# A change to a kernel

A Trainium2 kernel in Tile. Each change is traced through the code before it is run; then its result is given, and at the end why.

## The inputs

The reference program's inputs, by name, type and shape:

~~~text
x: float32 [3327, 64]
adj: float32 [3327, 3327]
L0_gnn_W1: float32 [64, 64]
L0_gnn_wih1: float32 [192, 64]
L0_gnn_whh1: float32 [192, 64]
L0_gnn_bih1: float32 [192]
L0_gnn_bhh1: float32 [192]
L0_gnn_W2: float32 [64, 64]
L0_gnn_wih2: float32 [192, 64]
L0_gnn_whh2: float32 [192, 64]
L0_gnn_bih2: float32 [192]
L0_gnn_bhh2: float32 [192]
L1_gnn_weight: float32 [64, 64]
L1_gnn_bias: float32 [64]
L2_gnn_W0: float32 [64, 64]
L2_gnn_b0: float32 [64]
L2_gnn_W1: float32 [64, 64]
L2_gnn_b1: float32 [64]
L2_gnn_W2: float32 [64, 64]
L2_gnn_b2: float32 [64]
L3_gnn_W: float32 [2, 128, 64]
~~~

## The kernel

This version passes the check below.

~~~python
from collections import deque
from contextlib import ExitStack
import concourse.bass as bass
import concourse.tile as tile
from concourse import mybir
from concourse.masks import make_identity
from concourse._compat import with_exitstack
F32 = mybir.dt.float32
BF16 = mybir.dt.bfloat16
I16 = mybir.dt.int16
AF = mybir.ActivationFunctionType
ALU = mybir.AluOpType
AX = mybir.AxisListType
N, D = 3327, 64
P = 128
NB = 13
NQ = 2 * NB
HALF = NB * P
NP = 2 * HALF
CH = [(0, 3), (3, 6), (6, 9), (9, 13)]
NC = len(CH)
CWM = 512
GROUPS = [(0, 1), (2, 3)]
GWM = 7 * P
EPS = 1e-5
TWO7 = float(2 ** 7)
TWO27 = float(2 ** 27)
CAP = 100.0
W1, IH1, HH1, W2, IH2, HH2 = 0, 1, 4, 7, 8, 11
WL1, WL2, WL3 = 14, 15, 18
NW = 22
NW_FIRST = 7
BI1, BH1, BI2, BH2, BL1 = 0, 3, 6, 9, 12
NBIAS = 13
PLAIN, RANKED, SQUARED = range(3)
KIND = [PLAIN, PLAIN, RANKED, SQUARED, SQUARED, SQUARED, PLAIN, PLAIN]
NBUF = 19
PREPARE = {PLAIN: 8, RANKED: 16, SQUARED: 8}
EXPAND = 2
LATER = 4
STREAM_US = 0.86
def chunk_of(b):
    return next(c for c, (b0, b1) in enumerate(CH) if b0 <= b < b1)
def sources_of(*chunks):
    return [s * NB + b for c in chunks for s in range(2) for b in range(*CH[c])]
@with_exitstack
def kernel_body(
    ctx: ExitStack,
    tc: tile.TileContext,
    x: bass.AP,
    adjT: bass.AP,
    weights: bass.AP,
    bias_cols: bass.AP,
    bias_rows: bass.AP,
    out: bass.AP,
):
    nc = tc.nc
    const = ctx.enter_context(tc.tile_pool(name="const", bufs=1))
    feat = ctx.enter_context(tc.tile_pool(name="feat", bufs=2))
    work = ctx.enter_context(tc.tile_pool(name="work", bufs=6))
    psum = ctx.enter_context(tc.tile_pool(name="psum", bufs=1, space=bass.MemoryType.PSUM))
    ET = mybir.EngineType
    ctx.enter_context(tc.manual_schedule(engines={ET.PE, ET.DVE, ET.Activation, ET.Pool, ET.SP}))
    xs = const.tile([P, NB, 2, D], F32, name="xs")
    for g0, g1 in (CH[0], (CH[0][1], NB)):
        nc.sync.dma_start(out=xs[:, g0:g1], in_=x[:, g0:g1])
    slots = [const.tile([P, 2, GWM], F32, name=f"adj{i}") for i in range(NBUF)]
    packed = slots[-1].rearrange("p s w -> p (s w)")[:, :NW * D].rearrange("p (w f) -> p w f", f=D)
    for h in range(2):
        nc.sync.dma_start(out=packed[h * D:(h + 1) * D], in_=weights)
    mhalf = const.tile([P, 8], F32, name="mhalf")
    nc.gpsimd.memset(mhalf, -0.5)
    bd = const.tile([P, NW, P], F32, name="bd")
    nc.gpsimd.memset(bd, 0.0)
    bcol = const.tile([P, NBIAS], F32, name="bcol")
    nc.scalar.dma_start(out=bcol[0:D], in_=bias_cols)
    nc.scalar.dma_start(out=bcol[D:P], in_=bias_cols)
    brow = const.tile([P, 4, D], F32, name="brow")
    nc.scalar.dma_start(
        out=brow[:, 0:3],
        in_=bass.AP(tensor=bias_rows.tensor, offset=bias_rows.offset, ap=[[0, P], [D, 3], [1, D]]),
    )
    ident = const.tile([P, P], F32, name="ident")
    make_identity(nc, ident)
    rest = const.tile([P, P], BF16, name="rest")
    tri = const.tile([P, P], BF16, name="tri")
    bitsb = const.tile([P, 1], F32, name="bitsb")
    bsum = const.tile([P, 2, 2], F32, name="bsum")
    def more_constants():
        for h in range(2):
            hs = slice(h * D, (h + 1) * D)
            nc.vector.tensor_copy(bd[hs, :, hs], packed[hs])
        ones = work.tile([P, P], BF16, name="t2")
        nc.gpsimd.memset(ones, 1.0)
        nc.gpsimd.affine_select(out=tri, in_=ones, pattern=[[-1, P]], compare_op=ALU.is_gt, fill=0.0,
                                base=0, channel_multiplier=1)
        nc.gpsimd.affine_select(out=tri, in_=tri, pattern=[[-1, P]], compare_op=ALU.not_equal, fill=-128.0,
                                base=0, channel_multiplier=1)
        nc.gpsimd.tensor_tensor(rest, ones, tri, ALU.subtract)
        nc.gpsimd.memset(bitsb, (CAP - 128.0) * TWO7)
        wide = work.tile([P, P], F32, name="t2")
        nc.gpsimd.memset(wide, 0.0)
        for i, (bi, bh) in enumerate(((BI1, BH1), (BI2, BH2))):
            nc.vector.tensor_add(bsum[:, i], bcol[:, bi:bi + 2], bcol[:, bh:bh + 2])
        nc.vector.tensor_scalar(wide[0:D], wide[0:D], bcol[0:D, BL1:BL1 + 1], None, op0=ALU.add)
        yield 3.0
        i, ps = take()
        mm(ps[:, :D], wide, ident[:, :D])
        nc.vector.tensor_copy(brow[:, 3], ps[:, :D])
        give(i)
        for wt, ih in ((W1, IH1), (W2, IH2)):
            yield 1.0
            i, ps = take()
            mm(ps[:, :P], bd[:, wt, :], ident)
            tr = work.tile([P, P], F32, name="t2")
            nc.scalar.copy(tr, ps[:, :P])
            give(i)
            yield 1.0
            i, ps = take()
            mm(ps[:, :3 * P], tr, bd[:, ih:ih + 3, :].rearrange("p g f -> p (g f)"))
            nc.vector.tensor_copy(bd[:, ih:ih + 3, :].rearrange("p g f -> p (g f)"), ps[:, :3 * P])
            give(i)
    def blocks(c):
        return CH[c][1] - CH[c][0]
    def width(c):
        return blocks(c) * P
    def mm(out, lhsT, rhs, start=True, stop=True, unchecked=False):
        for h in range(2):
            hs = slice(h * D, (h + 1) * D)
            nc.tensor.matmul(out[hs], lhsT[:, hs], rhs, start=start, stop=stop, skip_group_check=unchecked)
    pairs = [psum.tile([P, 2, CWM], F32, name=f"bank{i}") for i in range(4)]
    idle_sums, idle_temps = deque(range(4)), deque(range(4, 8))
    counting = []
    def bank(i):
        return pairs[i // 2][:, i % 2]
    def take(sums=False):
        pool = idle_sums if sums or counting else idle_temps
        for c in list(tasks):
            if not pool and c not in running:
                advance(c)
        i = pool.popleft()
        return i, bank(i)
    def give(i):
        (idle_sums if i < 4 else idle_temps).append(i)
    def nodes(c):
        return feat.tile([P, blocks(c), 2, D], F32, name=f"y{c}")
    def features(c):
        return feat.tile([P, width(c)], F32, name=f"hT{c}")
    def flat(t):
        return t.rearrange("p b s d -> p b (s d)")
    def groups(t):
        return t.rearrange("p b s d -> p (b s) d")
    def xchunk(c):
        return xs[:, CH[c][0]:CH[c][1]]
    def view(ps, c):
        return ps[:, :width(c)].rearrange("p (b f) -> p b f", f=P)
    tasks = {}
    running = set()
    def advance(c):
        running.add(c)
        try:
            tasks[c][1] = next(tasks[c][0])
        except StopIteration:
            del tasks[c]
        running.discard(c)
    def begin(c, task):
        finish(c)
        tasks[c] = [task, 0.0]
        advance(c)
    def finish(c):
        while c in tasks:
            advance(c)
    def spend(us):
        for c in list(tasks):
            if c in tasks and c not in running:
                tasks[c][1] -= us
                if tasks[c][1] <= 0:
                    advance(c)
    y = [[None] * NC for _ in range(8)]
    after = [None] * 8
    sums = {}
    dead = deque(range(NBUF))
    class Tile:
        def __init__(self, q, g, in_place):
            self.q, self.g, self.in_place, self.uses = q, g, in_place, 0
            self.b0 = CH[GROUPS[g][0]][0]
            self.w = sum(width(c) for c in GROUPS[g])
            self.slot = self.mask = self.before = None
            self.squares = set()
        def cols(self, c):
            w0 = (CH[c][0] - self.b0) * P
            return slice(w0, w0 + width(c))
        def load(self):
            self.slot = dead.popleft()
            w0 = self.b0 * P
            nc.sync.dma_start(out=slots[self.slot][:, :, :self.w],
                              in_=adjT[self.q * P:(self.q + 1) * P, :].rearrange(
                                  "p (s w) -> p s w", s=2)[:, :, w0:w0 + self.w])
        def view(self, *c):
            return slots[self.slot][:, :, self.cols(*c) if c else slice(0, self.w)]
        def used(self):
            self.uses -= 1
            if self.uses == 0:
                dead.append(self.slot)
    spare = []
    class Mask:
        def __init__(self, w):
            if not spare:
                i = dead.popleft()
                spare.extend([(i, 1), (i, 0)])
            self.at = spare.pop()
            i, h = self.at
            both = slots[i].bitcast(BF16).rearrange("p s w -> p (s w)")
            self.view = both[:, h * 2 * GWM:h * 2 * GWM + 2 * w].rearrange("p (s w) -> p s w", s=2)
        def free(self):
            i, h = self.at
            if (i, 1 - h) in spare:
                spare.remove((i, 1 - h))
                dead.append(i)
            else:
                spare.append(self.at)
    def square(sq, v, turn):
        if turn % 3:
            nc.scalar.activation(sq, v, AF.Square)
        else:
            nc.vector.tensor_tensor(sq, v, v, ALU.mult)
    newest = {}
    def prepare(k, c, t):
        if t.slot is None:
            t.load()
        if KIND[k] == RANKED and t.mask is None:
            t.mask, t.before = Mask(t.w), newest.get(t.g)
            nc.vector.tensor_scalar(t.mask.view, t.view(), 0.0, None, op0=ALU.not_equal)
            t.used()
            newest[t.g] = t.mask
        if KIND[k] == SQUARED and t.in_place and c not in t.squares:
            t.squares.add(c)
            square(t.view(c), t.view(c), t.q + c)
    def expand(k, c, t):
        w = width(c)
        if KIND[k] == PLAIN or t.in_place:
            return t.view(c)
        wide = work.tile([P, 2, CWM], I16 if KIND[k] == RANKED else F32, name="w4", bufs=4)[:, :, :w]
        if KIND[k] == SQUARED:
            square(wide, t.view(c), t.q + c)
            return wide
        if not counting:
            while len(idle_temps) < 4:
                advance(next(iter(tasks)))
            counting.append(True)
        a, b = GROUPS[t.g]
        pair = pairs[2 if c == a else 3]
        for s in range(2):
            if t.before is not None:
                mm(pair[:, s, :w], rest, t.before.view[:, s, t.cols(c)], start=False, unchecked=True)
            mm(pair[:, s, :w], tri, t.mask.view[:, s, t.cols(c)], start=t.before is None, unchecked=True)
        spend(STREAM_US * w / CWM)
        nc.scalar.activation(wide, pair[:, :, :w], AF.Relu, bias=bitsb, scale=-TWO7)
        if c == b:
            if t.before is not None:
                t.before.free()
            if t.q == 0:
                t.mask.free()
                if t.g == 1:
                    counting.clear()
        return wide.bitcast(BF16)
    def propagate(k, c, t, rhs, first, last):
        w = width(c)
        s, b = divmod(t.q, NB)
        cs = chunk_of(b)
        if y[k][cs] is None:
            finish(cs)
        if first:
            sums[k, c] = take(sums=True)
        acc = sums[k, c][1]
        terms = y[k][cs] if KIND[k] == RANKED else [y[k][cs]]
        for n, yk in enumerate(terms):
            yq = yk[:, b - CH[cs][0], s, :]
            for h in range(2):
                nc.tensor.matmul(acc[h * D:(h + 1) * D, :w], yq, rhs[:, h, :], start=first and n == 0,
                                 stop=last and n == len(terms) - 1)
        if KIND[k] != RANKED:
            t.used()
        spend(STREAM_US * w / CWM * (0.75 if KIND[k] == RANKED else 1.0))
        if last:
            begin(c, after[k](c, sums.pop((k, c))))
            if KIND[k] == RANKED and (t.g, c) == (1, NC - 1):
                dead.extend(parts.values())
    units = []
    def put(k, c, t):
        units.append((k, c, t))
        if KIND[k] != RANKED or c == GROUPS[t.g][0]:
            t.uses += 1
    def alone(g, k, order, sweep):
        tiles = [Tile(q, g, KIND[k] == SQUARED) for q in order]
        for t in tiles[:NQ - sweep]:
            for c in GROUPS[g]:
                put(k, c, t)
        for c in GROUPS[g]:
            for t in tiles[NQ - sweep:]:
                put(k, c, t)
    def joint(g, k, sweep):
        a, b = GROUPS[g]
        in_place = KIND[k] == KIND[k + 1] == SQUARED
        waiting = deque()
        def second():
            t = waiting.popleft()
            for c in (a, b):
                put(k + 1, c, t)
        for q in sources_of(*GROUPS[1 - g]):
            t = Tile(q, g, in_place)
            for c in (a, b):
                put(k, c, t)
            waiting.append(t)
            if len(waiting) > LATER:
                second()
        own = [[Tile(q, g, in_place) for q in sources_of(c)] for c in (a, b)]
        both = own[0] + own[1]
        for t in both[:-sweep]:
            for c in (a, b):
                put(k, c, t)
        for c in (a, b):
            for t in both[-sweep:]:
                put(k, c, t)
        while waiting:
            second()
        for t in own[0]:
            for c in (a, b):
                put(k + 1, c, t)
        for c in (a, b):
            for t in own[1]:
                put(k + 1, c, t)
    def run():
        count = {}
        prepared, expanded = 0, deque()
        for i, (k, c, t) in enumerate(units):
            while prepared < len(units) and prepared < i + PREPARE[KIND[units[prepared][0]]]:
                prepare(*units[prepared])
                prepared += 1
            while len(expanded) < min(EXPAND + 1, len(units) - i):
                expanded.append(expand(*units[i + len(expanded)]))
            n = count[k, c] = count.get((k, c), 0) + 1
            propagate(k, c, t, expanded.popleft(), n == 1, n == NQ)
    def evacuate(acc, c):
        m = work.tile([P, CWM], F32, name="t2")[:, :width(c)]
        if c % 2:
            nc.scalar.copy(m, acc[1][:, :width(c)])
        else:
            nc.vector.tensor_copy(m, acc[1][:, :width(c)])
        give(acc[0])
        return m
    def dense_to_nodes(terms, c):
        i, ps = take()
        v = view(ps, c)
        for b in range(blocks(c)):
            for t, (ft, w) in enumerate(terms):
                mm(v[:, b, :], ft[:, b * P:(b + 1) * P], bd[:, w, :],
                   start=(t == 0), stop=(t == len(terms) - 1))
        return i, v
    def transpose_to_nodes(ft, c):
        i, ps = take()
        v = view(ps, c)
        for b in range(blocks(c)):
            mm(v[:, b, :], ft[:, b * P:(b + 1) * P], ident)
        return i, v
    def transpose_to_features(h, c):
        i, ps = take()
        for b in range(blocks(c)):
            mm(ps[:, b * P:(b + 1) * P], h[:, b].rearrange("p s d -> p (s d)"), ident)
        ft = features(c)
        nc.scalar.copy(ft, ps[:, :width(c)])
        give(i)
        return ft
    def layernorm_relu(h, c, scale=None, pace=1.0):
        n = 2 * blocks(c)
        v = groups(xchunk(c))
        st = work.tile([P, 4, 8], F32, name="st", bufs=4)
        xc = work.tile([P, 8, D], F32, name="t2")
        nc.vector.tensor_reduce(st[:, 0, :n], v, AX.X, ALU.add)
        nc.vector.tensor_scalar(st[:, 1, :n], st[:, 0, :n], 1.0 / D, None, op0=ALU.mult)
        nc.vector.tensor_tensor(xc[:, :n], v, st[:, 1, :n, None].to_broadcast([P, n, D]), ALU.subtract)
        yield 1.5 * pace
        sq = work.tile([P, 8, D], F32, name="t2")
        nc.vector.tensor_tensor(sq[:, :n], xc[:, :n], xc[:, :n], ALU.mult)
        nc.vector.tensor_reduce(st[:, 2, :n], sq[:, :n], AX.X, ALU.add)
        nc.vector.tensor_scalar(st[:, 2, :n], st[:, 2, :n], 1.0 / D, EPS, op0=ALU.mult, op1=ALU.add)
        nc.gpsimd.tensor_tensor(st[:, 3, :n], st[:, 2, :n], mhalf[:, :n], ALU.pow)
        yield 2.5 * pace
        if scale is not None:
            nc.vector.tensor_scalar(st[:, 3, :n], st[:, 3, :n], scale, None, op0=ALU.mult)
        nc.vector.scalar_tensor_tensor(groups(h), xc[:, :n], 0.0, st[:, 3, :n, None].to_broadcast([P, n, D]),
                                       op0=ALU.max, op1=ALU.mult)
    def residual(v, c):
        nc.vector.tensor_tensor(flat(xchunk(c)), flat(xchunk(c)), v[1], ALU.add)
        give(v[0])
    def add_row(c, i):
        n = 2 * blocks(c)
        nc.gpsimd.tensor_tensor(groups(xchunk(c)), groups(xchunk(c)),
                                brow[:, i:i + 1, :].to_broadcast([P, n, D]), ALU.add)
    def gru(acc, c, hT, ih, hh, bi, bh, cell):
        w = width(c)
        m = evacuate(acc, c)
        yield 0.8
        rz = work.tile([P, 2, CWM], F32, name="w4", bufs=4)
        r, z = rz[:, 0, :w], rz[:, 1, :w]
        for g, gate in enumerate((r, z)):
            i, ps = take()
            mm(ps[:, :w], bd[:, hh + g, :], hT, stop=False)
            mm(ps[:, :w], bd[:, ih + g, :], m, start=False)
            nc.scalar.activation(gate, ps[:, :w], AF.Sigmoid, bias=bsum[:, cell, g:g + 1])
            give(i)
        pn = take(), take()
        for (_, ps), wt, ft in zip(pn, (hh + 2, ih + 2), (hT, m)):
            mm(ps[:, :w], bd[:, wt, :], ft)
        yield 1.0
        nt = work.tile([P, 2, CWM], F32, name="w4", bufs=4)
        t, n = nt[:, 0, :w], nt[:, 1, :w]
        nc.vector.scalar_tensor_tensor(t, pn[0][1][:, :w], bcol[:, bh + 2:bh + 3], r, op0=ALU.add, op1=ALU.mult)
        nc.vector.tensor_tensor(t, t, pn[1][1][:, :w], ALU.add)
        for i, _ in pn:
            give(i)
        nc.scalar.activation(n, t, AF.Tanh, bias=bcol[:, bi + 2:bi + 3])
        yield 1.3
        nc.vector.tensor_tensor(r, hT, n, ALU.subtract)
        nc.vector.tensor_tensor(r, r, z, ALU.mult)
        nc.vector.tensor_tensor(r, r, n, ALU.add)
        o = features(c)
        nc.vector.tensor_scalar(o, r, 0.0, None, op0=ALU.max)
        yield 2.4
        return o
    parts = {}
    def in_three(h, c):
        g = c // 2
        if g not in parts:
            parts[g] = dead.popleft()
        n = blocks(c) * 2 * D
        first = 3 * 2 * D * blocks(GROUPS[g][0]) if c == GROUPS[g][1] else 0
        room = slots[parts[g]].bitcast(BF16).rearrange("p s w -> p (s w)")
        terms = [room[:, first + i * n:first + (i + 1) * n] for i in range(3)]
        hf = h.rearrange("p b s d -> p (b s d)")
        for i in range(2):
            yield 0.8
            nc.scalar.copy(terms[i], hf)
            yield 0.8
            nc.vector.tensor_tensor(terms[2] if i else hf, hf, terms[i], ALU.subtract)
        return [t.rearrange("p (b s d) -> p b s d", s=2, d=D) for t in terms]
    hT = [None] * NC
    def before_0(c):
        h = nodes(c)
        yield from layernorm_relu(h, c)
        y[0][c] = h
        yield 1.0
        hT[c] = transpose_to_features(h, c)
    def after_0(c, acc):
        hT[c] = yield from gru(acc, c, hT[c], IH1, HH1, BI1, BH1, 0)
        i, v = transpose_to_nodes(hT[c], c)
        yield 0.8
        yk = nodes(c)
        nc.vector.tensor_copy(flat(yk), v)
        give(i)
        y[1][c] = yk
    def after_1(c, acc):
        h2T = yield from gru(acc, c, hT[c], IH2, HH2, BI2, BH2, 1)
        v = transpose_to_nodes(h2T, c)
        yield 0.8
        residual(v, c)
        yk = nodes(c)
        yield from layernorm_relu(yk, c, TWO27, pace=1.5)
        add_row(c, 3)
        y[2][c] = yield from in_three(yk, c)
    def after_2(c, acc):
        m = evacuate(acc, c)
        yield 0.8
        v = dense_to_nodes([(m, WL1)], c)
        yield 0.8
        residual(v, c)
        yk = nodes(c)
        yield from layernorm_relu(yk, c, pace=6.0 if c in GROUPS[0] else 1.0)
        add_row(c, 2)
        y[3][c] = yk
    def after_hop(k):
        def done(c, acc):
            m = evacuate(acc, c)
            yield 0.8
            v = dense_to_nodes([(m, WL2 + k - 3)], c)
            yield 0.8
            yk = nodes(c)
            n = 2 * blocks(c)
            nc.vector.tensor_tensor(groups(yk), v[1].rearrange("p b (s d) -> p (b s) d", d=D),
                                    brow[:, k - 3:k - 2, :].to_broadcast([P, n, D]), ALU.add)
            give(v[0])
            y[k + 1][c] = yk
        return done
    def after_5(c, acc):
        m = evacuate(acc, c)
        yield 0.8
        v = dense_to_nodes([(m, WL2 + 2)], c)
        yield 0.8
        residual(v, c)
        yk = nodes(c)
        yield from layernorm_relu(yk, c)
        y[6][c] = yk
        yield 0.8
        hT[c] = transpose_to_features(yk, c)
    def after_6(c, acc):
        m = evacuate(acc, c)
        yield 0.8
        v = dense_to_nodes([(hT[c], WL3 + 1), (m, WL3)], c)
        yk = nodes(c)
        nc.scalar.activation(flat(yk), v[1], AF.Tanh)
        give(v[0])
        y[7][c] = yk
        yield 1.2
        hT[c] = transpose_to_features(yk, c)
    def after_7(c, acc):
        m = evacuate(acc, c)
        yield 0.8
        v = dense_to_nodes([(hT[c], WL3 + 3), (m, WL3 + 2)], c)
        t = nodes(c)
        nc.scalar.activation(flat(t), v[1], AF.Tanh)
        give(v[0])
        yield 0.8
        nc.vector.tensor_tensor(flat(xchunk(c)), flat(xchunk(c)), flat(t), ALU.add)
        g0, g1 = CH[c]
        nc.scalar.dma_start(out=out[:, g0:g1], in_=xs[:, g0:g1])
    after[:] = [after_0, after_1, after_2, after_hop(3), after_hop(4), after_5, after_6, after_7]
    ascending = sources_of(*range(NC))
    descending = list(range(NQ))[::-1]
    alone(0, 0, ascending, sweep=2)
    joint(1, 0, sweep=3)
    alone(0, 1, ascending, sweep=6)
    alone(0, 2, descending, sweep=0)
    alone(1, 2, descending, sweep=0)
    alone(1, 3, ascending, sweep=6)
    joint(0, 3, sweep=8)
    joint(1, 4, sweep=8)
    joint(0, 5, sweep=8)
    joint(1, 6, sweep=8)
    alone(0, 7, ascending, sweep=6)
    for c in (0, 0, 1, 0, 1, 2, 1, 2, 3, 2, 3, 3):
        if c in tasks:
            advance(c)
        else:
            begin(c, before_0(c))
    begin(NC, more_constants())
    run()
    for c in list(tasks):
        finish(c)
def kernel(**inputs):
    import numpy as np
    import concourse.bacc as bacc
    from concourse.bass_utils import run_bass_kernel_spmd
    a = {k: np.asarray(v) for k, v in inputs.items()}
    xp = np.zeros((NP, D), a["x"].dtype)
    xp[:N] = a["x"]
    adjT = np.zeros((NP, NP), a["adj"].dtype)
    adjT[:N, :N] = a["adj"].T
    def gates(w):
        return [w[g * D:(g + 1) * D].T for g in range(3)]
    mats = [a["L0_gnn_W1"], *gates(a["L0_gnn_wih1"]), *gates(a["L0_gnn_whh1"]),
            a["L0_gnn_W2"], *gates(a["L0_gnn_wih2"]), *gates(a["L0_gnn_whh2"]),
            a["L1_gnn_weight"], a["L2_gnn_W0"].T, a["L2_gnn_W1"].T, a["L2_gnn_W2"].T,
            a["L3_gnn_W"][0, :D], a["L3_gnn_W"][0, D:], a["L3_gnn_W"][1, :D], a["L3_gnn_W"][1, D:]]
    cols = [a["L0_gnn_bih1"].reshape(3, D), a["L0_gnn_bhh1"].reshape(3, D),
            a["L0_gnn_bih2"].reshape(3, D), a["L0_gnn_bhh2"].reshape(3, D), a["L1_gnn_bias"][None]]
    arrays = {
        "in_x": np.ascontiguousarray(xp.reshape(2, NB, P, D).transpose(2, 1, 0, 3)),
        "in_adjT": adjT,
        "in_weights": np.ascontiguousarray(np.stack(mats, axis=1)),
        "in_bias_cols": np.ascontiguousarray(np.concatenate(cols, axis=0).T),
        "in_bias_rows": np.stack([a["L2_gnn_b0"], a["L2_gnn_b1"], a["L2_gnn_b2"]]),
    }
    nc = bacc.Bacc("TRN2", target_bir_lowering=False, num_devices=1)
    args = [nc.dram_tensor(k, v.shape, mybir.dt.from_np(v.dtype), kind="ExternalInput").ap()
            for k, v in arrays.items()]
    args.append(nc.dram_tensor("out_0", (P, NB, 2, D), F32, kind="ExternalOutput").ap())
    with tile.TileContext(nc) as tc:
        kernel_body(tc, *args)
    r = run_bass_kernel_spmd(nc, [arrays], core_ids=[0])
    got = r.results[0]["out_0"]
    return np.ascontiguousarray(got.transpose(2, 1, 0, 3).reshape(NP, D)[:N])
~~~

## The check

Each version is built for the chip and then run in the instruction-level simulator with its race detector on. The run must end, and the outputs must be finite and agree with the reference within bounds. A version can fail by a data race, a semaphore race, a deadlock, NaN or inf, wrong values, a read of memory that it has not written, or a refusal by the build. The simulator fills memory that was never written with NaN and refuses most reads of bytes that still belong to an earlier tile. Tile gives a tile its slot at its first write; tiles of one tag take their slots in the order in which the code first writes them, while other ready work may be reordered; a deadlock over slots is found when the kernel is built. The race detector takes semaphore waits and drains, with what follows from them, as order. Queue order serves between TensorE's matmuls and transposes, except in the row-tile case below; on another engine it does not order a compute instruction's write after an earlier compute instruction's read, whatever the distance. It also counts as data races, when nothing orders them, two engines on one PSUM bank and 32-partition quadrant, reads included; two matmuls from different row tiles of one tiling mode into one bank and quadrant; and two Pool instructions in which different Q7 cores both read or both write the same 16 partitions, the cores being counted from each operand's start partition. A wait on an engine's compute instruction covers its earlier compute instructions. Most reads of SBUF or PSUM bytes last written under another tensor's name are refused, padding included.

## Change 1, to the kernel above

~~~diff
--- before.py
+++ after.py
@@ -26,6 +26,7 @@
 TWO7 = float(2 ** 7)
 TWO27 = float(2 ** 27)
 CAP = 100.0
+BITS = (CAP - 128.0) * TWO7
 W1, IH1, HH1, W2, IH2, HH2 = 0, 1, 4, 7, 8, 11
 WL1, WL2, WL3 = 14, 15, 18
 NW = 22
@@ -34,10 +35,13 @@
 NBIAS = 13
 PLAIN, RANKED, SQUARED = range(3)
 KIND = [PLAIN, PLAIN, RANKED, SQUARED, SQUARED, SQUARED, PLAIN, PLAIN]
+COUNT = -1
 NBUF = 19
-PREPARE = {PLAIN: 8, RANKED: 16, SQUARED: 8}
+LOAD = 16
+PREPARE = {COUNT: 6, PLAIN: 6, RANKED: 12, SQUARED: 6}
 EXPAND = 2
-LATER = 4
+RESERVE = 3
+SPECIAL = None
 STREAM_US = 0.86
 def chunk_of(b):
     return next(c for c, (b0, b1) in enumerate(CH) if b0 <= b < b1)
@@ -82,22 +86,32 @@
     )
     ident = const.tile([P, P], F32, name="ident")
     make_identity(nc, ident)
-    rest = const.tile([P, P], BF16, name="rest")
     tri = const.tile([P, P], BF16, name="tri")
+    behind = const.tile([P, NQ - 1 + D], BF16, name="behind")
     bitsb = const.tile([P, 1], F32, name="bitsb")
+    totals = [const.tile([P, sum(CH[c][1] - CH[c][0] for c in g) * P], BF16, name=f"totals{i}")
+              for i, g in enumerate(GROUPS)]
+    lastw = [const.tile([P, sum(CH[c][1] - CH[c][0] for c in g) * P], I16, name=f"lastw{i}")
+             for i, g in enumerate(GROUPS)]
+    lasty = const.tile([P, 2, 3, D], BF16, name="lasty")
     bsum = const.tile([P, 2, 2], F32, name="bsum")
+    nc.gpsimd.memset(behind, 0.0)
+    nc.gpsimd.memset(behind[:, 0:NQ], 1.0)
+    nc.gpsimd.affine_select(out=behind[:, NQ - 1:NQ], in_=behind[:, NQ - 1:NQ], pattern=[[0, 1]],
+                            compare_op=ALU.is_gt, fill=0.0, base=2 - P, channel_multiplier=1)
     def more_constants():
         for h in range(2):
             hs = slice(h * D, (h + 1) * D)
             nc.vector.tensor_copy(bd[hs, :, hs], packed[hs])
-        ones = work.tile([P, P], BF16, name="t2")
-        nc.gpsimd.memset(ones, 1.0)
-        nc.gpsimd.affine_select(out=tri, in_=ones, pattern=[[-1, P]], compare_op=ALU.is_gt, fill=0.0,
+        full = work.tile([P, P], BF16, name="t2")
+        nc.gpsimd.memset(full, -TWO7)
+        nc.gpsimd.affine_select(out=tri, in_=full, pattern=[[-1, P]], compare_op=ALU.is_gt, fill=0.0,
                                 base=0, channel_multiplier=1)
-        nc.gpsimd.affine_select(out=tri, in_=tri, pattern=[[-1, P]], compare_op=ALU.not_equal, fill=-128.0,
+        nc.gpsimd.affine_select(out=tri, in_=tri, pattern=[[-1, P]], compare_op=ALU.not_equal, fill=TWO7 * TWO7,
                                 base=0, channel_multiplier=1)
-        nc.gpsimd.tensor_tensor(rest, ones, tri, ALU.subtract)
-        nc.gpsimd.memset(bitsb, (CAP - 128.0) * TWO7)
+        nc.gpsimd.memset(tri[:, P - 1:P], 0.0)
+        nc.gpsimd.memset(bitsb, BITS)
+        nc.gpsimd.memset(lasty, 0.0)
         wide = work.tile([P, P], F32, name="t2")
         nc.gpsimd.memset(wide, 0.0)
         for i, (bi, bh) in enumerate(((BI1, BH1), (BI2, BH2))):
@@ -124,28 +138,26 @@
         return CH[c][1] - CH[c][0]
     def width(c):
         return blocks(c) * P
-    def mm(out, lhsT, rhs, start=True, stop=True, unchecked=False):
+    def mm(out, lhsT, rhs, start=True, stop=True):
         for h in range(2):
             hs = slice(h * D, (h + 1) * D)
-            nc.tensor.matmul(out[hs], lhsT[:, hs], rhs, start=start, stop=stop, skip_group_check=unchecked)
-    pairs = [psum.tile([P, 2, CWM], F32, name=f"bank{i}") for i in range(4)]
+            nc.tensor.matmul(out[hs], lhsT[:, hs], rhs, start=start, stop=stop)
     idle_sums, idle_temps = deque(range(4)), deque(range(4, 8))
-    counting = []
-    def bank(i):
-        return pairs[i // 2][:, i % 2]
+    banks = [psum.tile([P, CWM], F32, name=f"sum{i}") for i in range(4)]
+    banks += [psum.tile([P, CWM], F32, name=f"temp{i}") for i in range(4)]
     def take(sums=False):
-        pool = idle_sums if sums or counting else idle_temps
+        pool = idle_sums if sums else idle_temps
         for c in list(tasks):
             if not pool and c not in running:
                 advance(c)
         i = pool.popleft()
-        return i, bank(i)
+        return i, banks[i]
     def give(i):
         (idle_sums if i < 4 else idle_temps).append(i)
     def nodes(c):
         return feat.tile([P, blocks(c), 2, D], F32, name=f"y{c}")
     def features(c):
-        return feat.tile([P, width(c)], F32, name=f"hT{c}")
+        return feat.tile([P, width(c)], F32, name=f"hT{c}", bufs=1)
     def flat(t):
         return t.rearrange("p b s d -> p b (s d)")
     def groups(t):
@@ -170,6 +182,9 @@
     def finish(c):
         while c in tasks:
             advance(c)
+    def later_task(us, task):
+        yield us
+        yield from task
     def spend(us):
         for c in list(tasks):
             if c in tasks and c not in running:
@@ -185,7 +200,7 @@
             self.q, self.g, self.in_place, self.uses = q, g, in_place, 0
             self.b0 = CH[GROUPS[g][0]][0]
             self.w = sum(width(c) for c in GROUPS[g])
-            self.slot = self.mask = self.before = None
+            self.slot = self.mask = None
             self.squares = set()
         def cols(self, c):
             w0 = (CH[c][0] - self.b0) * P
@@ -224,123 +239,226 @@
             nc.scalar.activation(sq, v, AF.Square)
         else:
             nc.vector.tensor_tensor(sq, v, v, ALU.mult)
-    newest = {}
     def prepare(k, c, t):
-        if t.slot is None:
-            t.load()
-        if KIND[k] == RANKED and t.mask is None:
-            t.mask, t.before = Mask(t.w), newest.get(t.g)
-            nc.vector.tensor_scalar(t.mask.view, t.view(), 0.0, None, op0=ALU.not_equal)
+        if t is SPECIAL:
+            return
+        kind = KIND[k] if k != COUNT else COUNT
+        if kind in (RANKED, COUNT) and t.mask is None:
+            t.mask = Mask(t.w)
+            rows = P - 1 if kind == RANKED else P
+            nc.vector.tensor_scalar(t.mask.view[:rows], t.view()[:rows], 0.0, None, op0=ALU.not_equal)
             t.used()
-            newest[t.g] = t.mask
-        if KIND[k] == SQUARED and t.in_place and c not in t.squares:
+            if kind == RANKED:
+                for ch in GROUPS[t.g]:
+                    finish(("count", ch))
+                for s in range(2):
+                    nc.gpsimd.dma_start(out=t.mask.view[P - 1:P, s, :],
+                                        in_=totals[t.g][s * D + t.q:s * D + t.q + 1, :])
+        if kind == SQUARED and t.in_place and c not in t.squares:
             t.squares.add(c)
             square(t.view(c), t.view(c), t.q + c)
     def expand(k, c, t):
+        if k == COUNT:
+            return None
         w = width(c)
-        if KIND[k] == PLAIN or t.in_place:
+        if t is SPECIAL:
+            g = c // 2
+            w0 = (CH[c][0] - CH[GROUPS[g][0]][0]) * P
+            return lastw[g][:, w0:w0 + w].bitcast(BF16)
+        if KIND[k] == PLAIN or (KIND[k] == SQUARED and t.in_place):
             return t.view(c)
         wide = work.tile([P, 2, CWM], I16 if KIND[k] == RANKED else F32, name="w4", bufs=4)[:, :, :w]
         if KIND[k] == SQUARED:
             square(wide, t.view(c), t.q + c)
             return wide
-        if not counting:
-            while len(idle_temps) < 4:
-                advance(next(iter(tasks)))
-            counting.append(True)
-        a, b = GROUPS[t.g]
-        pair = pairs[2 if c == a else 3]
         for s in range(2):
-            if t.before is not None:
-                mm(pair[:, s, :w], rest, t.before.view[:, s, t.cols(c)], start=False, unchecked=True)
-            mm(pair[:, s, :w], tri, t.mask.view[:, s, t.cols(c)], start=t.before is None, unchecked=True)
-        spend(STREAM_US * w / CWM)
-        nc.scalar.activation(wide, pair[:, :, :w], AF.Relu, bias=bitsb, scale=-TWO7)
-        if c == b:
-            if t.before is not None:
-                t.before.free()
-            if t.q == 0:
-                t.mask.free()
-                if t.g == 1:
-                    counting.clear()
+            i, ps = take()
+            mm(ps[:, :w], tri, t.mask.view[:, s, t.cols(c)])
+            if s:
+                nc.vector.tensor_scalar(wide[:, s], ps[:, :w], BITS, 0.0, op0=ALU.add, op1=ALU.max)
+            else:
+                nc.scalar.activation(wide[:, s], ps[:, :w], AF.Relu, bias=bitsb)
+            give(i)
+        spend(STREAM_US * w / CWM * 0.5)
+        if c == GROUPS[t.g][1]:
+            t.mask.free()
         return wide.bitcast(BF16)
+    ranks_left = set(sources_of(*GROUPS[0]))
+    counts = {}
+    def count(t, first, last):
+        for c in GROUPS[t.g]:
+            w = width(c)
+            if first:
+                counts[c] = take()
+            for s in range(2):
+                nc.tensor.matmul(counts[c][1][s * D:(s + 1) * D, :w], behind[:, NQ - 1 - t.q:NQ - 1 - t.q + D],
+                                 t.mask.view[:, s, t.cols(c)], start=first, stop=last)
+            spend(STREAM_US * w / CWM * 0.25)
+            if last:
+                begin(("count", c), count_done(c))
+        t.mask.free()
+    def count_done(c):
+        g = c // 2
+        w = width(c)
+        w0 = (CH[c][0] - CH[GROUPS[g][0]][0]) * P
+        i, ps = counts.pop(c)
+        yield 0.8
+        nc.scalar.copy(totals[g][:, w0:w0 + w], ps[:, :w])
+        u = work.tile([P, CWM], F32, name="t2")[:, :w]
+        nc.vector.scalar_tensor_tensor(u, ps[:, :w], -TWO7, last_masks[g][1][:, w0:w0 + w], op0=ALU.mult, op1=ALU.add)
+        give(i)
+        yield 0.8
+        nc.scalar.activation(lastw[g][:, w0:w0 + w], u, AF.Relu, bias=bitsb)
+        if c == GROUPS[g][1]:
+            last_masks[g][0].free()
+    last_masks = {}
+    def mask_last(g):
+        w = sum(width(c) for c in GROUPS[g])
+        w0 = CH[GROUPS[g][0]][0] * P
+        room = Mask(w)
+        v = room.view.rearrange("p s w -> p (s w)").bitcast(F32)
+        last_masks[g] = room, v
+        nc.gpsimd.memset(v, 0.0)
+        rows = adjT.rearrange("(q p) (s n) -> q p s n", p=P, s=2)
+        for s in range(2):
+            nc.sync.dma_start(out=v[s * D:s * D + NQ], in_=rows[:, P - 1, s, w0:w0 + w])
+        yield 12.0
+        nc.vector.tensor_scalar(v, v, 0.0, 129.0 * TWO7, op0=ALU.not_equal, op1=ALU.mult)
     def propagate(k, c, t, rhs, first, last):
+        if k == COUNT:
+            count(t, first, last)
+            return
         w = width(c)
-        s, b = divmod(t.q, NB)
-        cs = chunk_of(b)
-        if y[k][cs] is None:
-            finish(cs)
         if first:
             sums[k, c] = take(sums=True)
         acc = sums[k, c][1]
-        terms = y[k][cs] if KIND[k] == RANKED else [y[k][cs]]
-        for n, yk in enumerate(terms):
-            yq = yk[:, b - CH[cs][0], s, :]
+        if t is SPECIAL:
+            for ch in range(NC):
+                if ch != c:
+                    finish(ch)
+            terms = [[lasty[:, h, i, :] for h in range(2)] for i in range(3)]
+            rhs = [rhs, rhs]
+        else:
+            s, b = divmod(t.q, NB)
+            cs = chunk_of(b)
+            if y[k][cs] is None:
+                finish(cs)
+            terms = [[yk[:, b - CH[cs][0], s, :]] * 2 for yk in (y[k][cs] if KIND[k] == RANKED else [y[k][cs]])]
+            rhs = [rhs[:, h, :] for h in range(2)]
+            if KIND[k] != RANKED:
+                t.used()
+        for n, yq in enumerate(terms):
             for h in range(2):
-                nc.tensor.matmul(acc[h * D:(h + 1) * D, :w], yq, rhs[:, h, :], start=first and n == 0,
+                nc.tensor.matmul(acc[h * D:(h + 1) * D, :w], yq[h], rhs[h], start=first and n == 0,
                                  stop=last and n == len(terms) - 1)
-        if KIND[k] != RANKED:
-            t.used()
+        if KIND[k] == RANKED and c == NC - 1 and t is not SPECIAL and chunk_of(t.q % NB) in GROUPS[0]:
+            ranks_left.discard(t.q)
+            if not ranks_left:
+                dead.append(parts[0])
         spend(STREAM_US * w / CWM * (0.75 if KIND[k] == RANKED else 1.0))
         if last:
             begin(c, after[k](c, sums.pop((k, c))))
-            if KIND[k] == RANKED and (t.g, c) == (1, NC - 1):
-                dead.extend(parts.values())
+            if KIND[k] == RANKED and c == NC - 1:
+                dead.append(parts[1])
     units = []
     def put(k, c, t):
         units.append((k, c, t))
-        if KIND[k] != RANKED or c == GROUPS[t.g][0]:
+        if k == COUNT or KIND[k] != RANKED or c == GROUPS[t.g][0]:
             t.uses += 1
-    def alone(g, k, order, sweep):
-        tiles = [Tile(q, g, KIND[k] == SQUARED) for q in order]
+    class Counting:
+        def __init__(self, g, lag):
+            self.g, self.lag, self.waiting = g, lag, deque()
+        def add(self, t):
+            self.waiting.append(t)
+            if len(self.waiting) > self.lag:
+                self.next()
+        def next(self):
+            put(COUNT, self.g, self.waiting.popleft())
+        def rest(self):
+            while self.waiting:
+                self.next()
+    def alone(g, k, sweep, lag=None):
+        tiles = [Tile(q, g, KIND[k] == SQUARED) for q in sources_of(*range(NC))]
+        counting = Counting(g, lag)
         for t in tiles[:NQ - sweep]:
             for c in GROUPS[g]:
                 put(k, c, t)
+            if lag is not None:
+                counting.add(t)
         for c in GROUPS[g]:
             for t in tiles[NQ - sweep:]:
                 put(k, c, t)
-    def joint(g, k, sweep):
+                if lag is not None and c == GROUPS[g][0]:
+                    counting.add(t)
+        counting.rest()
+    def joint(g, k, sweep, later, lag=None):
         a, b = GROUPS[g]
-        in_place = KIND[k] == KIND[k + 1] == SQUARED
+        in_place = KIND[k] != PLAIN and KIND[k + 1] == SQUARED
         waiting = deque()
-        def second():
-            t = waiting.popleft()
+        counting = Counting(g, lag)
+        def both(t):
             for c in (a, b):
-                put(k + 1, c, t)
+                put(k, c, t)
+            if lag is not None:
+                counting.add(t)
+        def second(n):
+            for _ in range(n):
+                if waiting:
+                    t = waiting.popleft()
+                    for c in (a, b):
+                        put(k + 1, c, t)
         for q in sources_of(*GROUPS[1 - g]):
             t = Tile(q, g, in_place)
-            for c in (a, b):
+            both(t)
+            waiting.append(t)
+            if len(waiting) > later:
+                second(1)
+        own = [[Tile(q, g, in_place) for q in sources_of(c)] for c in (a, b)]
+        all_own = own[0] + own[1]
+        for t in all_own[:-sweep]:
+            both(t)
+            second(2)
+        counting.rest()
+        for c in (a, b):
+            for t in all_own[-sweep:]:
                 put(k, c, t)
-            waiting.append(t)
-            if len(waiting) > LATER:
-                second()
-        own = [[Tile(q, g, in_place) for q in sources_of(c)] for c in (a, b)]
-        both = own[0] + own[1]
-        for t in both[:-sweep]:
-            for c in (a, b):
-                put(k, c, t)
-        for c in (a, b):
-            for t in both[-sweep:]:
-                put(k, c, t)
-        while waiting:
-            second()
+                if lag is not None and c == a:
+                    counting.add(t)
+            if KIND[k] == RANKED:
+                units.append((k, c, SPECIAL))
+        counting.rest()
+        second(len(waiting))
         for t in own[0]:
             for c in (a, b):
                 put(k + 1, c, t)
         for c in (a, b):
             for t in own[1]:
                 put(k + 1, c, t)
+            if KIND[k + 1] == RANKED:
+                units.append((k + 1, c, SPECIAL))
     def run():
-        count = {}
-        prepared, expanded = 0, deque()
+        total = {}
+        for k, c, t in units:
+            total[k, c] = total.get((k, c), 0) + 1
+        done = {}
+        loaded, prepared, expanded = 0, 0, deque()
         for i, (k, c, t) in enumerate(units):
-            while prepared < len(units) and prepared < i + PREPARE[KIND[units[prepared][0]]]:
+            while loaded < len(units) and loaded < i + LOAD:
+                u = units[loaded][2]
+                if u is not SPECIAL and u.slot is None:
+                    if len(dead) <= RESERVE and loaded > i + EXPAND:
+                        break
+                    u.load()
+                loaded += 1
+            while prepared < loaded and prepared < i + PREPARE[KIND[units[prepared][0]] if units[prepared][0] != COUNT
+                                                               else COUNT]:
                 prepare(*units[prepared])
                 prepared += 1
             while len(expanded) < min(EXPAND + 1, len(units) - i):
+                assert prepared > i + len(expanded)
                 expanded.append(expand(*units[i + len(expanded)]))
-            n = count[k, c] = count.get((k, c), 0) + 1
-            propagate(k, c, t, expanded.popleft(), n == 1, n == NQ)
+            n = done[k, c] = done.get((k, c), 0) + 1
+            propagate(k, c, t, expanded.popleft(), n == 1, n == total[k, c])
     def evacuate(acc, c):
         m = work.tile([P, CWM], F32, name="t2")[:, :width(c)]
         if c % 2:
@@ -419,8 +537,9 @@
         nc.vector.tensor_tensor(t, t, pn[1][1][:, :w], ALU.add)
         for i, _ in pn:
             give(i)
+        yield 1.0
         nc.scalar.activation(n, t, AF.Tanh, bias=bcol[:, bi + 2:bi + 3])
-        yield 1.3
+        yield 0.8
         nc.vector.tensor_tensor(r, hT, n, ALU.subtract)
         nc.vector.tensor_tensor(r, r, z, ALU.mult)
         nc.vector.tensor_tensor(r, r, n, ALU.add)
@@ -443,7 +562,15 @@
             nc.scalar.copy(terms[i], hf)
             yield 0.8
             nc.vector.tensor_tensor(terms[2] if i else hf, hf, terms[i], ALU.subtract)
-        return [t.rearrange("p (b s d) -> p b s d", s=2, d=D) for t in terms]
+        terms = [t.rearrange("p (b s d) -> p b s d", s=2, d=D) for t in terms]
+        yield 1.5
+        b0, b1 = CH[c]
+        for s in range(2):
+            for h in range(2):
+                for i in range(3):
+                    q = h * D + s * NB
+                    nc.gpsimd.dma_start(out=lasty[q + b0:q + b1, h, i, :], in_=terms[i][P - 1:P, :, s, :])
+        return terms
     hT = [None] * NC
     def before_0(c):
         h = nodes(c)
@@ -475,7 +602,7 @@
         yield 0.8
         residual(v, c)
         yk = nodes(c)
-        yield from layernorm_relu(yk, c, pace=6.0 if c in GROUPS[0] else 1.0)
+        yield from layernorm_relu(yk, c, pace=1.0)
         add_row(c, 2)
         y[3][c] = yk
     def after_hop(k):
@@ -524,25 +651,23 @@
         g0, g1 = CH[c]
         nc.scalar.dma_start(out=out[:, g0:g1], in_=xs[:, g0:g1])
     after[:] = [after_0, after_1, after_2, after_hop(3), after_hop(4), after_5, after_6, after_7]
-    ascending = sources_of(*range(NC))
-    descending = list(range(NQ))[::-1]
-    alone(0, 0, ascending, sweep=2)
-    joint(1, 0, sweep=3)
-    alone(0, 1, ascending, sweep=6)
-    alone(0, 2, descending, sweep=0)
-    alone(1, 2, descending, sweep=0)
-    alone(1, 3, ascending, sweep=6)
-    joint(0, 3, sweep=8)
-    joint(1, 4, sweep=8)
-    joint(0, 5, sweep=8)
-    joint(1, 6, sweep=8)
-    alone(0, 7, ascending, sweep=6)
+    alone(0, 0, sweep=2, lag=5)
+    joint(1, 0, sweep=3, later=4, lag=2)
+    joint(0, 1, sweep=6, later=10)
+    joint(1, 2, sweep=6, later=5)
+    joint(0, 3, sweep=8, later=4)
+    joint(1, 4, sweep=8, later=4)
+    joint(0, 5, sweep=8, later=4)
+    joint(1, 6, sweep=8, later=4)
+    alone(0, 7, sweep=6)
     for c in (0, 0, 1, 0, 1, 2, 1, 2, 3, 2, 3, 3):
         if c in tasks:
             advance(c)
         else:
             begin(c, before_0(c))
     begin(NC, more_constants())
+    begin(NC + 1, mask_last(0))
+    begin(NC + 2, later_task(60.0, mask_last(1)))
     run()
     for c in list(tasks):
         finish(c)
~~~

### Trace

1. Hunks in order.
- `BITS`, `COUNT`, `LOAD`, `RESERVE`, `SPECIAL`; new `PREPARE` depths.
- `rest` removed; `behind` [128,89] bf16, `totals` (768 and 896 columns, bf16), `lastw` (same widths, I16) and `lasty` [128,2,3,64] bf16 added.
- `tri` rebuilt with scale -128, diagonal 16384, column 127 zeroed; `lasty` memset.
- `mm` loses `unchecked`; eight single-bank PSUM tiles; `counting` gone.
- `features` gets `bufs=1`.
- `later_task`; `Tile.before` dropped.
- `prepare`: masks for COUNT and RANKED, gpsimd DMA of a `totals` row into mask partition 127.
- `expand`: one `tri` matmul per `s` in a temp bank.
- New `count`, `count_done`, `mask_last`.
- `propagate`: SPECIAL units; `parts` released separately.
- `put`, `Counting`, `alone`, `joint`, `run` reworked.
- `gru` yields moved; `in_three` fills `lasty` by DMA; pace changed; new unit order; two new tasks.

2. SBUF in bytes per partition. Slots 19×7168 = 136192; `xs` 6656; `bd` 11264; `brow` 1024; `ident` 512; `tri` 256; small tiles about 200; y tags 2×6656 = 13312; `t2` 6×2048 = 12288; `w4` 4×4096 = 16384; `st` 512.
- hT falls from 13312 to 6656.
- Added: 178 + 3328 + 3328 + 768 = 7602; `rest` returns 256.
- Net growth about 690; total about 212860. The Trainium skill's page "SBUF — State Buffer" gives about 208 KiB usable, 212992 bytes. The margin is about 130 bytes before padding, and the exact limit is only approximate. The suspicion stays open.

3. Does `bufs=1` on `hT{c}` deadlock? In `gru` the old `hT` is last read at `nc.vector.tensor_tensor(r, hT, n, ALU.subtract)`, and `o = features(c)` is first written three DVE instructions later from `r`. In `after_6` the `dense_to_nodes` matmuls read `hT[c]` before the scalar copy in `transpose_to_features`. `h2T` is read by `transpose_to_nodes` before `after_5` allocates again. Each reader precedes the next writer in program order, so no cycle forms.

4. `mask_last(g)`, shapes. `w = sum(width(c) for c in GROUPS[g])` is 768 for g=0. `Mask(w).view` is `both[:, h*1792 : h*1792 + 2*w]` as [128, 2, 768] bf16. Flattened it has 1536 bf16; `.bitcast(F32)` gives [128, 768]. The DMA writes `v[0:26]` and `v[64:90]` from `rows[:, 127, s, 0:768]`, shape [26, 768]. These agree. Byte offset 3584 is a multiple of 4. For g=1: 1792 bf16 become 896 fp32, columns 768:1664 of 1664. The memset covers all 128 partitions before the in-place `tensor_scalar` reads them.

5. Is `last_masks[g]` present when `count_done` looks it up?
- g=0: `begin(NC + 1, mask_last(0))` runs to the first yield, after the assignment.
- The conversion waits 12 µs of `spend`; pass 0 spends more than 52×0.645 = 33 µs before the last count, so it is traced first.
- g=1: the task starts after 60 µs and converts 12 µs later. `alone(0,0)` spends 33.5 plus counts 26×2×0.16 = 8.4, about 42 µs.
- `joint(1,0)` before its last count: k=0 units, 26×(0.645+0.86) = 39; k=1 units of the 12 waiting tiles, 18; counts about 9.8. That reaches about 108 µs, beyond 72. The assignment and the conversion both precede `count_done(2)`.

6. Temp banks. `count` holds two of the four temps from the first to the last count unit. `gru` needs `pn = take(), take()`, two banks, after each gate bank has been given back. For g=0 the counts end just after `after_0(0)` and `after_0(1)` begin. An empty pool makes `take` advance the tasks not running, each at most once, until one gives a bank: a `count_done` task gives its bank on its second advance, and a `gru` parked at its first `yield 1.0` gives two. Whether `popleft` ever meets an empty deque depends on pacing; the traced points each had a giver.

7. `SPECIAL = None` in `run`. `u = units[loaded][2]` is tested with `u is not SPECIAL`; `prepare` returns early; `expand` tests `k == COUNT`, then `t is SPECIAL`. SPECIAL units are appended directly, without `put`. In `propagate` the `ranks_left` line tests `t is not SPECIAL` before `t.q`. No attribute of None is touched.

8. Counting arithmetic. For tile q, `behind[:, 25-q : 25-q+64]`: output row m uses column 25-q+m. Columns 0..24 are ones, so m<q gets the whole column sum. Column 25 (m=q) keeps partitions with p+2-128>0, that is p=127 only. Columns beyond are zero. So `totals[m]` is the count in tiles after m plus the mask of row 127 of m. In `expand`, `tri[127, j]` is -128 for j<127, so the total enters as rank. Counts up to 256 are exact in bf16; above that the Relu clamps anyway. Column 127 of `tri` is zero, so row 127 gets relu(BITS) = 0. SPECIAL then supplies it: u = -128·(T+1) + 129·128 = 128·(128-T), plus BITS gives 128·(100-T), matching the regular row (16384 - 128·rank - 3584). The values agree.

9. In-place squaring. `joint(1,2)` has `in_place` True for RANKED then SQUARED. The mask is built in `prepare` of the k=2 unit before any k=3 prepare squares the same tile, since prepare follows unit order. In `joint(0,1)` `in_place` is False. In `joint(1,2)` `uses` keeps each tile until its last unit.

10. The `lasty` DMA: `out=lasty[q+b0:q+b1, h, i, :]` is [blocks, 64] over partitions; `in_=terms[i][127:128, :, s, :]` is [1, blocks, 64] on one partition, row step 128 elements. Each side takes partitions from dim 0 only, as "DMA: Bandwidth & Descriptors" demands, and the dtypes match. The shapes differ in rank; whether the builder accepts that is not shown in the printed lines. Rows run from `h*64 + s*13 + b`, which equals `h*64 + q` and matches the `lastw` partitions; the other rows are zero from the memset, so one rhs serves both h.

11. Pool neighbours. `nc.gpsimd.memset(tri[:, P-1:P], 0.0)` and the `behind` writes start at partition 0, so each core keeps its own 16 partitions. Tile orders the overwrites.

12. PSUM engines. `count_done` reads `ps` from ScalarE, then from VectorE; both are one tile, and Tile serializes two engines on one bank. The `scalar_tensor_tensor` has one PSUM input. In `expand`, s=0 and s=1 use separate banks. All matmuls span 128 contraction rows, so there is no row tiling. The `wide[:, s]` write is fp32 to I16 in SBUF, on VectorE for s=1 and on ScalarE for s=0, with integer values.

13. Release of `parts`. Pass 2 for chunks 0 and 1 ends in `joint(0,1)`, before chunk 3's pass-2 units. `parts[0]` returns once chunk 3 has consumed all group-0 sources; chunk 2's units on them come earlier. The DMA reads of `terms` were traced before. SPECIAL at chunk 0 calls `finish` on the other chunks, so `lasty` is complete; y[2][0] was finished by its consumers.

14. Slots in `joint(0,1)`: 11 waiting tiles, two `parts`, masks up to 12 units ahead and loads held back by `RESERVE`. An empty `dead` is possible but not established. `totals[0]` is complete through `finish(("count", ch))`.

15. Weighing. No fault is certain. The open risks are all at build time: the SBUF margin in step 2, deque exhaustion, and the rank-mismatched DMA. The riskiest new access is the DMA of `totals` into mask row 127, closed by `finish(("count", ch))` in front of it. A pass is forecast, with a build refusal as the next most likely outcome.

Verdict before the run: it passes the check (chance of passing: 57 in 100).

### Result

The version deadlocked.

~~~text
DeadlockException: Deadlock detected!
Tile w4_1747 (needed by I-1753, InstTensorScalarPtr from kernel.py::278) is waiting for a slot of tag 'w4' (without tag= or offset=, a tile's tag is its name) of pool 'work' (bufs=4); all of that tag's slots are held by w4_1698, w4_1720, w4_1723, w4_1735.
If the tiles on a line above must be live at the same time, raise bufs= for their tag or give some of them another tag.
  line 702, in kernel: with tile.TileContext(nc) as tc:
~~~

## Trying a fix

Tile `w4_1747` is a ranked `wide`. Six instructions after its creation, I-1753 is its DVE half, a write the change added. Counting back, the holders are `rz` (1698) and `nt` (1720) of chunk 0's `gru` in `after_1`, then two earlier `wide` tiles (1723, 1735). `joint(0, 1)` ends its sweep with six chunk-1 units and goes straight to pass 2, whose look-ahead expands during them. DVE stops at I-1753, yet the subtractions and products that release `rz` and `nt` stand behind it on DVE. The older `wide` tiles wait for `y[2][0]`, made by that same `gru`. The new unit order set this off. Chunk 1's `gru` would meet it next. Gate tiles must be released in program order before `expand` claims a slot; step 2 leaves no room for a fifth 4096-byte buffer.

~~~diff
--- before.py
+++ after.py
@@ -169,4 +169,5 @@
     tasks = {}
     running = set()
+    gating = []
     def advance(c):
         running.add(c)
@@ -268,4 +269,6 @@
         if KIND[k] == PLAIN or (KIND[k] == SQUARED and t.in_place):
             return t.view(c)
+        while gating:
+            advance(gating[0])
         wide = work.tile([P, 2, CWM], I16 if KIND[k] == RANKED else F32, name="w4", bufs=4)[:, :, :w]
         if KIND[k] == SQUARED:
@@ -517,4 +520,5 @@
                                 brow[:, i:i + 1, :].to_broadcast([P, n, D]), ALU.add)
     def gru(acc, c, hT, ih, hh, bi, bh, cell):
+        gating.append(c)
         w = width(c)
         m = evacuate(acc, c)
@@ -546,4 +550,5 @@
         o = features(c)
         nc.vector.tensor_scalar(o, r, 0.0, None, op0=ALU.max)
+        gating.remove(c)
         yield 2.4
         return o
~~~

Chunk 0's gates end before the first ranked tile is claimed. Chunk 1's `gru` starts with two ranked tiles live and ends before the third, so the peak is two plus `rz` and `nt`: four, the tag's `bufs`. No SBUF is added. Advancing tasks early shifts temp banks and slots slightly, but the failing build traced its deques without running empty. A race or value fault behind the deadlock remains the larger risk; a pass is more likely than not. Chance of passing: 72 in 100.

The patched version passed the check.

The run confirms that draining `gating` before `expand` claims a tile removes the deadlock; the patched version was not run on a chip. The try's sentence that chunk 1's `gru` would meet the deadlock next is not borne out: by the printed order and pacing, the ranked tiles live around that `gru` read sources of chunk 0, so once `y[2][0]` is made they drain without it. The "first ranked tile" of the try is the first one for `own[0]`; `joint(0, 1)` expands ranked tiles for sources of chunks 2 and 3 earlier, before this `gru` begins. Matching the holders' ids to `rz`, `nt` and `wide` is a recount from the code, since the message gives only ids. The patch cures the fault, giving up the overlap of ranked expansion with an unfinished gate computation.

## Why change 1 failed

The rule comes from the message: tiles of one tag that are live together need as many slots. Three expansions and the two tiles of one `gru` make five against four. Too many tiles only wait as long as some holder can still be released; here no holder could.

The earlier kernel shared the tag too, but `alone(0, 2, descending, sweep=0)` began with sources of chunk 3, long finished, so its `wide` tiles drained without the running `gru`. The unit order did not act alone: the change also replaced the pause of 1.3 after the Tanh by 1.0 before it and 0.8 after it. By the printed pacing, the old pause would have put the last gate instructions of chunk 0 in front of the third expansion.

On a chip. The build stops while the instructions are being ordered, so no program exists and nothing reaches a chip.

The trace in hindsight. No step counted the live tiles of tag `w4`. Step 2 lists it only as space ("`w4` 4×4096 = 16384"), step 3 tests slot deadlock only for `hT{c}`, and step 12 checks only the banks and dtype behind "the `wide[:, s]` write". Step 14 visits `joint(0,1)` but counts only `dead`. The trace assumed that an unchanged `bufs=4` still sufficed under the new unit order.

The printed code shows otherwise. `name="w4", bufs=4` stands three times, `EXPAND + 1` is 3, and `gru` keeps `rz` and `nt` across yields. In `joint`, `for t in own[0]` puts RANKED units that need `y[2][0]` directly behind the sweep that paces `after_1(0)`.

Step 15's list of open risks was therefore incomplete, and its "No fault is certain" was false. The risks that it did list did not come true: the patched version changes neither the SBUF total of step 2 nor the `lasty` DMA of step 10, and it built with no deque found empty.

To carry over. When a change reorders units or alters their pacing so that a lookahead queue overlaps a generator task using the same pool tag, add up the tiles that both hold at once against `bufs`. Then check whether every holder's last reader lies behind, or depends on work behind, the write that needs the next slot.
